# A change to a kernel

A Trainium2 kernel in Tile for eight cores. Each change is traced through the code before it is run; then its result is given, and at the end why.

## The inputs

From the reference program:

~~~python
kernel_name = 'mk_recurrent_d1_jaxref_r8_89405d'
_drawn_inputs = setup_float32
def setup_float32(seed: int=0):
    np.random.seed(seed)
    _w = jnp.asarray
    def _L0_attn_setup():
        import jax, jax.numpy as jnp
        import numpy as np
        D = 128
        H = 16
        DH = D // H
        key = jax.random.key(0)
        ks = jax.random.split(key, 7)
        s = 0.02
        return {'z': jax.random.normal(ks[0], (8, 128, D), dtype=jnp.float32), 'ln_w': jnp.ones((D,), dtype=jnp.float32), 'ln_b': jnp.zeros((D,), dtype=jnp.float32), 'W_qkv': jax.random.normal(ks[1], (D, 3 * D), dtype=jnp.float32) * s, 'b_qkv': jnp.zeros((3 * D,), dtype=jnp.float32), 'W_proj': jax.random.normal(ks[2], (D, D), dtype=jnp.float32) * s, 'b_proj': jnp.zeros((D,), dtype=jnp.float32)}
    _L0_attn_in = _L0_attn_setup()
    def _L0_ffn_setup():
        import jax, jax.numpy as jnp
        import numpy as np
        from jax import lax
        D = 128
        H = 512
        E = 8
        TOPK = 2
        key = jax.random.key(0)
        ks = jax.random.split(key, 7)
        s = 0.02
        return {'x': jax.random.normal(ks[0], (2, 256, D), dtype=jnp.float32), 'W1': jax.random.normal(ks[1], (E, D, H), dtype=jnp.float32) * s, 'b1': jnp.zeros((E, H), dtype=jnp.float32), 'W2': jax.random.normal(ks[2], (E, H, D), dtype=jnp.float32) * s, 'b2': jnp.zeros((E, D), dtype=jnp.float32), 'Wr': jax.random.normal(ks[3], (D, E), dtype=jnp.float32) * s, 'br': jnp.zeros((E,), dtype=jnp.float32)}
    _L0_ffn_in = _L0_ffn_setup()
    _d = {'L0_attn_z': _L0_attn_in['z'], 'L0_attn_ln_w': _L0_attn_in['ln_w'], 'L0_attn_ln_b': _L0_attn_in['ln_b'], 'L0_attn_W_qkv': _L0_attn_in['W_qkv'], 'L0_attn_b_qkv': _L0_attn_in['b_qkv'], 'L0_attn_W_proj': _L0_attn_in['W_proj'], 'L0_attn_b_proj': _L0_attn_in['b_proj'], 'L0_ffn_W1': _L0_ffn_in['W1'], 'L0_ffn_b1': _L0_ffn_in['b1'], 'L0_ffn_W2': _L0_ffn_in['W2'], 'L0_ffn_b2': _L0_ffn_in['b2'], 'L0_ffn_Wr': _L0_ffn_in['Wr'], 'L0_ffn_br': _L0_ffn_in['br']}
    _x0 = _d['L0_attn_z']
    _d['L0_attn_z'] = jax.random.normal(jax.random.fold_in(jax.random.key(0), 1), (4, 1024, 128), dtype=_x0.dtype)
    del _x0
    return _d
def setup_float32(seed=0):
    import zlib
    import numpy as np
    out = dict(_drawn_inputs(seed))
    spreads = {'L0_attn_ln_w': (1.0, 0.6),
     'L0_attn_ln_b': (0.0, 0.8),
     'L0_attn_b_qkv': (0.0, 0.8),
     'L0_attn_b_proj': (0.0, 0.8),
     'L0_ffn_b1': (0.0, 0.8),
     'L0_ffn_b2': (0.0, 0.1),
     'L0_ffn_br': (0.0, 0.1)}
    factors = {'L0_attn_W_qkv': 8.0, 'L0_attn_W_proj': 8.0, 'L0_ffn_W1': 2.961, 'L0_ffn_W2': 2.671}
    for name, (base, spread) in spreads.items():
        noise = np.random.default_rng([zlib.crc32(name.encode()), seed]).standard_normal(out[name].shape)
        drawn = base * np.exp(spread * noise) if base else spread * noise
        out[name] = jnp.asarray(drawn.astype(out[name].dtype))
    for name, factor in factors.items():
        out[name] = (out[name] * factor).astype(out[name].dtype)
    return out
def setup_inputs():
    return {k: jnp.asarray(v).astype(jnp.bfloat16) for k, v in setup_float32(0).items()}
~~~

## The kernel

This version passes the check below.

~~~python
import math
from contextlib import ExitStack
import concourse.bass as bass
import concourse.tile as tile
from concourse import mybir
from concourse.libnrt import (
    PhysicalAddress,
    get_dma_mask_from_physical,
    logical_to_physical_core_id,
)
FP32 = mybir.dt.float32
BF16 = mybir.dt.bfloat16
I32 = mybir.dt.int32
I16 = mybir.dt.int16
ACT = mybir.ActivationFunctionType
ALU = mybir.AluOpType
AX = mybir.AxisListType
P = 128
D = 128
H = 16
DH = 8
E = 8
HID = 512
EPS = 1e-5
LOG2E = 1.4426950408889634
QSCALE = 128.0 * LOG2E / math.sqrt(DH)
EXP_SCALE = math.log(2.0) / 128.0
EXP_STEPS = (0, 43, 85)
EXP_W = (331 / 1024, 259.5 / 1024, 206 / 1024)
EXP_BIAS = 127 * 128
DEN_LO = 1e-30
DEN_HI = 1e33
def plan(prm, pool_from=10.0, njobs=64):
    ACT, DVH, FILL, HALF, USE, SW = 0.904, 0.6, 0.262, 0.131, 0.131, 0.109
    NE = njobs // 8
    t = {"pe": 0.0, "act": 0.0, "dve": 0.0, "pool": pool_from}
    ev = []
    afree, dfree = [0.0, 0.0], [0.0, 0.0]
    nxt = 0
    dj, dh = None, 0
    ready, use_cnt, used, seen = [], 0, {}, set()
    alloc, avfree, ot, extra = [], {}, {}, {}
    dq = []
    mode = "f"
    summed = summed2 = False
    def on(e, start, dur, what):
        s = max(t[e], start)
        t[e] = s + dur
        ev.append((s, len(ev), e, what))
        return s + dur
    def flush(limit):
        while dq:
            dq.sort(key=lambda x: x[0])
            if max(t["dve"], dq[0][0]) >= limit:
                break
            r, d, w, after = dq.pop(0)
            after(on("dve", r, d, w))
    def av_ok(g):
        if g in alloc:
            return True
        if alloc and alloc[-1] != g - 1:
            return False
        return len(alloc) < 2 or avfree.get(alloc[-2], 1e9) <= now
    while use_cnt < njobs:
        now = t["pe"]
        flush(now)
        ready.sort(key=lambda r: r[2])
        cand = [r for r in ready if r[0] <= now and av_ok(r[2] // 8)
                and (r[1] == 0 or (r[2] // 8, r[2] % 2) in used)]
        fills = []
        ia = min(range(2), key=lambda i: afree[i])
        idv = min(range(2), key=lambda i: dfree[i])
        if dj is not None:
            if dfree[idv] <= now:
                fills.append((t["dve"], "d"))
        elif nxt < njobs - prm["tail"] and dfree[idv] <= now:
            k = nxt
            dveload = t["dve"] + sum(x[1] for x in dq)
            if (k // 8, k % 2) in seen and dveload - now < prm["dslack"]:
                fills.append((t["dve"] + 0.0, "d"))
        if nxt < njobs and afree[ia] <= now:
            fills.append((t["act"] - prm["abias"], "a"))
        if not summed and all(ot.get(g, 1e9) <= now for g in range(4)) and dfree[idv] <= now and dj is None:
            fills.append((now + 0.3, "s"))
        fills.sort()
        urgent = fills and fills[0][0] - now < prm["urg"]
        do = None
        if mode == "u":
            do = "use" if cand and not urgent else ("fill" if fills else ("use" if cand else None))
        else:
            if fills:
                do = "fill"
            elif cand:
                nf = min([x for x in afree + dfree if x > now] or [1e9])
                if len(cand) >= prm["batch"] or nf - now > prm["wait"]:
                    do = "use"
        if do is None:
            if not summed2 and nxt == njobs and dj is None and ot.get(NE - 2, 1e9) <= now:
                do = "sum2"
            elif extra.get("turn", 1e9) <= now:
                do = "turn"
            elif extra.get("proj", 1e9) <= now:
                do = "proj"
        if do == "fill":
            kind = fills[0][1]
            sw = SW if mode == "u" else 0
            mode = "f"
            if kind == "a":
                k = nxt
                nxt += 1
                seen.add((k // 8, k % 2))
                e = on("pe", now, FILL + sw, ("fill", k, ia))
                a = on("act", e + 0.2, ACT, ("act", k))
                afree[ia] = a + 0.1
                ready.append([a + 0.1, 0, k, 1])
            elif kind == "d":
                if dj is None:
                    dj, dh = nxt, 0
                    nxt += 1
                e = on("pe", now, HALF + sw, ("half", dj, dh, idv))
                flush(max(t["dve"], e + 0.2))
                d = on("dve", e + 0.2, DVH, ("dve", dj, dh))
                dfree[idv] = d + 0.1
                dh += 1
                if dh == 2:
                    k = dj
                    dj = None
                    done = []
                    cell = {"n": 0, "t": 0}
                    def fin(x, k=k, cell=cell):
                        cell["n"] += 1
                        cell["t"] = max(cell["t"], x)
                        if cell["n"] == 2:
                            ready.append([cell["t"] + 0.1, 1, k, 3])
                    for i in (2, 1):
                        p = max(t["pool"], d + 0.155) + 1.003
                        if p - d < prm["plim"] and (i == 2 or prm["both"]):
                            fin(on("pool", d + 0.155, 1.003, ("copy", k, i)))
                        else:
                            dq.append((d, 0.335, ("copy", k, i), fin))
            else:
                e = on("pe", now, 0.8 + sw, ("sum", idv))
                summed = True
                def after(x, idv=idv):
                    dfree[idv] = x + 0.1
                    extra["turn"] = x + 0.1
                dfree[idv] = 1e9
                dq.append((e + 0.2, 0.67, ("sumact",), after))
        elif do == "use":
            r = cand[0]
            ready.remove(r)
            k, g = r[2], r[2] // 8
            if g not in alloc:
                alloc.append(g)
            sw = SW if mode != "u" else 0
            mode = "u"
            e = on("pe", now, USE * r[3] + sw, ("use", k))
            used[(g, k % 2)] = 1
            used[g] = used.get(g, 0) + 1
            use_cnt += 1
            if used[g] == 8 and g != NE - 1:
                def after(x, g=g):
                    avfree[g] = x + 0.1
                    ot[g] = x + 0.1
                dq.append((e + 0.2, 0.6, ("av", g), after))
        elif do == "sum2":
            summed2 = True
            mode = "f"
            on("pe", now, 0.6, ("sum2", idv))
        elif do == "turn":
            extra.pop("turn")
            mode = "f"
            e = on("pe", now, 0.25, ("turn",))
            dq.append((e + 0.2, 0.36, ("onT",), lambda x: extra.__setitem__("proj", x + 0.1)))
        elif do == "proj":
            extra.pop("proj")
            mode = "f"
            e = on("pe", now, 0.25, ("proj",))
            dq.append((e + 0.2, 0.75, ("combine",), lambda x: None))
        else:
            times = [r[0] for r in ready] + afree + dfree + list(avfree.values()) + list(ot.values()) + list(extra.values())
            times += [t["dve"]]
            times = [x for x in times if now < x < 1e8]
            if dq:
                times.append(max(t["dve"], min(x[0] for x in dq)) + 1e-3)
                times = [x for x in times if x > now]
            if not times:
                flush(1e9)
                raise RuntimeError(("stuck", now, nxt, use_cnt, dj))
            t["pe"] = min(times)
            flush(t["pe"] + 1e-6)
    flush(1e9)
    return sorted(ev)
POOL_FROM = 14.0
GATE_AT = 5.0
PLAN = dict(batch=3, urg=0.2, wait=0.4, dslack=1.8, abias=0.3, plim=2.5, both=1, tail=4)
def input_shard_spec():
    return {"L0_attn_z": (("core_a", "core_b"), None, None)}
def kernel(tc, ins, outs):
    nc = tc.nc
    out = outs[0]
    z = ins["L0_attn_z"]
    ET = mybir.EngineType
    pid = nc.sync.partition_id()
    half = nc.sync.snap(pid % 2)
    off_own = half * 512
    off_oth = 512 - half * 512
    ctx = ExitStack()
    order_ctx = ExitStack()
    order_ctx.enter_context(tc.manual_schedule(engines={ET.PE, ET.Activation, ET.DVE, ET.Pool}))
    const = ctx.enter_context(tc.tile_pool(name="const", bufs=1))
    work = ctx.enter_context(tc.tile_pool(name="work", bufs=2))
    ptp = ctx.enter_context(tc.tile_pool(name="ptp", bufs=9))
    utp = ctx.enter_context(tc.tile_pool(name="utp", bufs=6))
    ywp = ctx.enter_context(tc.tile_pool(name="ywp", bufs=4))
    htp = ctx.enter_context(tc.tile_pool(name="htp", bufs=10))
    psS = ctx.enter_context(tc.tile_pool(name="psS", bufs=2, space=bass.MemoryType.PSUM))
    psH = ctx.enter_context(tc.tile_pool(name="psH", bufs=1, space=bass.MemoryType.PSUM))
    psA = ctx.enter_context(tc.tile_pool(name="psA", bufs=2, space=bass.MemoryType.PSUM))
    hh = psH.tile([P, 2, 512], FP32, name="hh", tag="H")
    hslot = hh[:].rearrange("p j (s c) -> p j s c", s=2)
    bank = [0]
    def next_bank():
        bank[0] ^= 1
        return hh[:, bank[0], :]
    xall = const.tile([P, 8, D], BF16, name="xall")
    w1raw = const.tile([P, E, HID], BF16, name="w1raw")
    w1last = const.tile([P, E, HID], BF16, name="w1last")
    w1 = const.tile([P, E, HID], BF16, name="w1")
    w2 = const.tile([P, E, 4, D], BF16, name="w2")
    wqkv = const.tile([P, 3 * D], BF16, name="wqkv")
    wp = const.tile([P, D], BF16, name="wp")
    wr = const.tile([P, E], BF16, name="wr")
    b2 = const.tile([E, D], BF16, name="b2")
    lnw = const.tile([P, 1], BF16, name="lnw")
    lnb = const.tile([P, 1], BF16, name="lnb")
    bv = const.tile([P, 1], BF16, name="bv")
    bqk = const.tile([1, 2 * D], BF16, name="bqk")
    bpb = const.tile([P, D], BF16, name="bpb")
    brb = const.tile([P, E], BF16, name="brb")
    W1 = ins["L0_ffn_W1"]
    W2 = ins["L0_ffn_W2"]
    row = lambda ap: ap.rearrange("(o c) -> o c", o=1)
    col = lambda ap: ap.rearrange("(p o) -> p o", o=1)
    nc.sync.dma_start(out=xall[:, 0:4, :], in_=z[0, bass.ds(off_own, 512), :].rearrange("(p n) d -> p n d", n=4))
    nc.sync.dma_start(out=xall[:, 4:8, :], in_=z[0, bass.ds(off_oth, 512), :].rearrange("(p n) d -> p n d", n=4))
    def load_w1(eng, e0, e1):
        eng.dma_start(out=w1raw[:, e0:e1, :], in_=W1[e0:e1].rearrange("e d h -> d e h"))
        eng.dma_start(out=w1last[0:127, e0:e1, :],
                      in_=W1[e0:e1, 127, :].rearrange("(o e) h -> o e h", o=1).broadcast_to([127, e1 - e0, HID]))
    def load_w2(eng, e0, e1):
        eng.dma_start(out=w2[:, e0:e1], in_=W2[e0:e1].rearrange("e (p c) d -> p e c d", c=4))
    nc.scalar.preload_act_table(ACT.Sqrt)
    nc.scalar.dma_start(out=wr[:], in_=ins["L0_ffn_Wr"][:, :])
    nc.scalar.dma_start(out=brb[:], in_=row(ins["L0_ffn_br"]).broadcast_to([P, E]))
    nc.scalar.dma_start(out=lnw[:], in_=col(ins["L0_attn_ln_w"]))
    nc.scalar.dma_start(out=lnb[:], in_=col(ins["L0_attn_ln_b"]))
    nc.scalar.dma_start(out=bqk[:], in_=row(ins["L0_attn_b_qkv"][0:2 * D]))
    load_w1(nc.sync, 0, 2)
    nc.sync.dma_start(out=w1[127:128], in_=ins["L0_ffn_b1"].rearrange("(o e) h -> o e h", o=1))
    nc.sync.dma_start(out=wqkv[:], in_=ins["L0_attn_W_qkv"][:, :])
    load_w1(nc.sync, 2, 4)
    nc.sync.dma_start(out=b2[:], in_=ins["L0_ffn_b2"][:, :])
    load_w2(nc.sync, 0, 4)
    load_w1(nc.sync, 4, 6)
    load_w1(nc.sync, 6, 8)
    load_w2(nc.sync, 4, 8)
    nc.sync.dma_start(out=wp[:], in_=ins["L0_attn_W_proj"][:, :])
    nc.sync.dma_start(out=bv[:], in_=col(ins["L0_attn_b_qkv"][2 * D:3 * D]))
    nc.sync.dma_start(out=bpb[:], in_=row(ins["L0_attn_b_proj"]).broadcast_to([P, D]))
    def zeros(shape, name, eng=None):
        n = math.prod(shape[1:])
        t = const.tile([shape[0], n // 2], FP32, name=name)
        (eng or nc.gpsimd).memset(t[:], 0.0)
        return t[:].bitcast(BF16)
    warm = const.tile([P, 512], BF16, name="warm")
    nc.vector.memset(warm[:], 0.0)
    vaugs = [nc_v.rearrange("p (c h r) -> p c h r", c=8, h=H)
             for nc_v in [zeros([P, 8 * H * 32], "vaug0", nc.vector)]]
    ident = zeros([P, P], "ident")
    nc.gpsimd.affine_select(out=ident, in_=ident, compare_op=ALU.not_equal, fill=1.0,
                            base=0, pattern=[[-1, P]], channel_multiplier=1)
    xn = const.tile([P, 4, D], BF16, name="xn")
    nc.gpsimd.memset(xn[:, :, 127:128], 1.0)
    mhalf = const.tile([P, 4], FP32, name="mhalf")
    nc.gpsimd.memset(mhalf[:], -0.5)
    wqp = zeros([P, 256], "wqp").rearrange("p (t b r) -> p t b r", t=2, b=8)
    wkp = zeros([P, 256], "wkp").rearrange("p (t b r) -> p t b r", t=2, b=8)
    bqp = zeros([1, 256], "bqp").rearrange("p (t b r) -> p t b r", t=2, b=8)
    bkp = zeros([1, 256], "bkp").rearrange("p (t b r) -> p t b r", t=2, b=8)
    nc.gpsimd.memset(bkp[:, :, :, 8:9], 1.0)
    one = const.tile([1, 1], BF16, name="one")
    nc.gpsimd.memset(one[:], 1.0)
    onesb = const.tile([P, P], BF16, name="onesb")
    nc.gpsimd.memset(onesb[:], 1.0)
    sel = zeros([P, P], "sel")
    blk = const.tile([P, 8], FP32, name="blk")
    nc.vector.tensor_reduce(out=blk[:], in_=ident.rearrange("p (b r) -> p b r", b=8), axis=AX.X, op=ALU.add)
    nc.vector.tensor_scalar(out=sel.rearrange("p (b r) -> p b r", b=8)[:, :, 8], in0=blk[:], scalar1=-0.5, scalar2=None,
                            op0=ALU.mult)
    qmask = const.tile([P, 4], FP32, name="qmask")
    nc.vector.tensor_add(qmask[:], blk[:, 0:4], blk[:, 4:8])
    sel18 = const.tile([P, 2, 9], BF16, name="sel18")
    idq = ident.rearrange("p (jj ci r) -> p jj ci r", jj=2, ci=2)
    nc.gpsimd.tensor_add(sel18[:], idq[:, :, 0, 0:9], idq[:, :, 1, 0:9])
    vaug = vaugs[0]
    for i in range(len(EXP_W)):
        vaugs.append(const.tile([P, 8, H, 9], BF16, name=f"vaug{i + 1}"))
    nc.gpsimd.memset(vaug[:, :, :, 8:9], 1.0)
    zp = const.tile([P, 8, D], BF16, name="zp")
    xnT = const.tile([P, 512], BF16, name="xnT")
    xT = const.tile([P, 512], BF16, name="xT")
    znT = const.tile([P, 1024], BF16, name="znT")
    lnw32 = const.tile([P, 2], FP32, name="lnw32")
    rst = const.tile([P, 2, 8], FP32, name="rst")
    mv = const.tile([P, 8, 2], FP32, name="mv")
    vv = const.tile([P, 2, 8], FP32, name="vv")
    mean = mv[:, :, 0]
    bn = const.tile([P, 8, 6], FP32, name="bn")
    sq = const.tile([P, 2, 4], FP32, name="sq")
    def stats(n0, n1):
        for n in range(n0, n1):
            nc.vector.bn_stats(out=bn[:, n, :], in_=xall[:, n, :])
    def aggr(n0, n1):
        for n in range(n0, n1):
            nc.vector.bn_aggr(out=mv[:, n, :], in_=bn[:, n, :])
        nc.vector.tensor_scalar(out=vv[:, 0, n0:n1], in0=mv[:, n0:n1, 1], scalar1=EPS, scalar2=None, op0=ALU.add)
        nc.vector.tensor_scalar(out=vv[:, 1, n0:n1], in0=mv[:, n0:n1, 1], scalar1=1.0 + EPS, scalar2=EPS * EPS,
                                op0=ALU.mult, op1=ALU.add)
    def w1_less_last(eng, e0, e1):
        eng.tensor_sub(w1[0:127, e0:e1, :], w1raw[0:127, e0:e1, :], w1last[0:127, e0:e1, :])
    def apply(n):
        nc.vector.tensor_scalar(out=zp[:, n, :], in0=xall[:, n, :], scalar1=mv[:, n, 0:1],
                                scalar2=rst[:, 1, n:n + 1], op0=ALU.subtract, op1=ALU.mult)
    def transpose4(src, n0):
        tp = psA.tile([P, 512], BF16, name="tp", tag="av")
        for n in range(4):
            nc.tensor.transpose(tp[:, n * P:(n + 1) * P], src[:, n0 + n, :], ident)
        return tp
    def warm_up(n):
        ps = next_bank()
        for _ in range(n):
            nc.tensor.matmul(ps, lhsT=warm[:, 0:P], rhs=warm[:], start=True, stop=True)
    warm_up(8)
    tpx = transpose4(xall, 0)
    warm_up(8)
    stats(0, 4)
    aggr(0, 4)
    nc.scalar.activation(sq[:], vv[:, :, 0:4], ACT.Sqrt)
    nc.scalar.preload_act_table(ACT.Gelu)
    stats(4, 6)
    nc.vector.reciprocal(rst[:, :, 0:4], sq[:])
    for n in range(4):
        nc.vector.tensor_scalar(
            out=xn[:, n, 0:127], in0=xall[:, n, 0:127], scalar1=mv[:, n, 0:1],
            scalar2=rst[:, 0, n:n + 1], op0=ALU.subtract, op1=ALU.mult)
    tp = psA.tile([P, 512], BF16, name="tp", tag="av")
    for n in range(4):
        nc.tensor.transpose(tp[:, n * P:(n + 1) * P], xn[:, n, :], ident)
    bcol = const.tile([P, 4], FP32, name="bcol")
    swr = const.tile([P, E], FP32, name="swr")
    lg = const.tile([P, 4, E], FP32, name="lg")
    wts = const.tile([P, 4, E], FP32, name="wts")
    wtb = const.tile([P, 4, E], BF16, name="wtb")
    wT = const.tile([E, 512], BF16, name="wT")
    yacc = const.tile([P, 4, D], FP32, name="yacc")
    qp = const.tile([P, 2, 4, 512], BF16, name="qp")
    kp = const.tile([P, 2, 1024], BF16, name="kp")
    w1v = w1[:].rearrange("p e (h c) -> p e c h", c=4)
    def zn_half(hf):
        tp = transpose4(zp, hf * 4)
        nc.vector.tensor_scalar(out=znT[:, hf * 512:(hf + 1) * 512], in0=tp[:], scalar1=lnw32[:, 0:1],
                                scalar2=lnw32[:, 1:2], op0=ALU.mult, op1=ALU.add)
    def router():
        nc.vector.tensor_copy(swr[:], rps[:, 4, :])
        yield
        per_tok = lambda ap: ap.broadcast_to([P, 4, E])
        per_exp = lambda t: t[:].rearrange("p (o e) -> p o e", o=1).broadcast_to([P, 4, E])
        nc.vector.tensor_mul(lg[:], per_exp(swr), per_tok(mv[:, 0:4, 0:1]))
        yield
        nc.vector.tensor_sub(lg[:], rps[:, 0:4, :], lg[:])
        yield
        nc.vector.tensor_mul(lg[:], lg[:], per_tok(rst[:, 0, 0:4].rearrange("p (n o) -> p n o", o=1)))
        yield
        nc.vector.tensor_add(lg[:], lg[:], per_exp(brb))
        yield
        top8 = work.tile([P, 4, 8], FP32, name="top8", tag="top8")
        for n in range(4):
            nc.vector.max(out=top8[:, n, :], in_=lg[:, n, :])
        msk = work.tile([P, 4, E], FP32, name="msk", tag="msk")
        ex = work.tile([P, 4, E], FP32, name="ex", tag="ex")
        yield
        nc.vector.tensor_sub(ex[:], lg[:], top8[:, :, 0:1].broadcast_to([P, 4, E]))
        nc.vector.tensor_tensor(out=msk[:], in0=lg[:], in1=top8[:, :, 1:2].broadcast_to([P, 4, E]), op=ALU.is_ge)
        th = work.tile([P, 4, E], FP32, name="th", tag="th")
        nc.scalar.activation(th[:], ex[:], ACT.Tanh, scale=0.5)
        yield
        yield
        yield
        dn = work.tile([P, 4, E], FP32, name="dn", tag="dn")
        nc.vector.tensor_scalar(out=dn[:], in0=th[:], scalar1=-1.0, scalar2=1.0, op0=ALU.mult, op1=ALU.add)
        yield
        nc.vector.reciprocal(dn[:], dn[:])
        yield
        nc.vector.scalar_tensor_tensor(out=ex[:], in0=th[:], scalar=1.0, in1=dn[:], op0=ALU.add, op1=ALU.mult)
        yield
        nc.vector.tensor_mul(ex[:], ex[:], msk[:])
        yield
        rsum = work.tile([P, 4], FP32, name="rsum", tag="rsum")
        nc.vector.tensor_reduce(out=rsum[:], in_=ex[:], axis=AX.X, op=ALU.add)
        yield
        nc.vector.reciprocal(rsum[:], rsum[:])
        yield
        nc.vector.tensor_mul(wts[:], ex[:], rsum[:].rearrange("p (n o) -> p n o", o=1).broadcast_to([P, 4, E]))
    def b2_term():
        nc.vector.tensor_copy(wtb[:], wts[:])
        tp2 = psA.tile([E, 512], BF16, name="tp2", tag="av")
        for n in range(4):
            nc.tensor.transpose(tp2[:, n * P:(n + 1) * P], wtb[:, n, :], ident)
        nc.vector.tensor_copy(wT[:], tp2[:])
        yps = psA.tile([P, 4, D], FP32, name="yps", tag="av")
        for n in range(4):
            nc.tensor.matmul(yps[:, n, :], lhsT=wT[:, n * P:(n + 1) * P], rhs=b2[:], start=(n == 0), stop=True,
                             skip_group_check=True)
        yw = ywp.tile([P, 4, D], FP32, name="yw", tag="yw")
        nc.vector.tensor_copy(yw[:], yps[:])
        nc.gpsimd.tensor_add(yacc[:], yacc[:], yw[:])
    def qk_bias():
        bcol_ps = psA.tile([P, 4], FP32, name="bcol_ps", tag="av")
        for i, (bp_) in enumerate((bqp, bkp)):
            for g in range(2):
                nc.tensor.matmul(bcol_ps[:, i * 2 + g:i * 2 + g + 1], lhsT=bp_[:, g].rearrange("p b r -> p (b r)"),
                                 rhs=one[:], start=True, stop=True)
        nc.vector.tensor_copy(bcol[:], bcol_ps[:])
    class Gelu:
        def __init__(self, e, cp, hts):
            self.e, self.cp, self.hts = e, cp, hts
            self.lag = 1
        def fill(self):
            self.ps = psS.tile([P, 1024], FP32, name="hp", tag="S")
            for ci in range(2):
                c = self.cp * 2 + ci
                sl = self.ps[:, ci * 512:(ci + 1) * 512]
                nc.tensor.matmul(sl, lhsT=w1v[:, self.e, c, :], rhs=xnT[:], start=True, stop=True)
        def act(self):
            ht = htp.tile([P, 1024], BF16, name="ht", tag="ht")
            nc.scalar.activation(ht[:], self.ps[:], ACT.Gelu)
            self.hts[self.cp] = ht
        def use(self):
            if self.cp == 0:
                return
            e, hts = self.e, self.hts
            yps = psA.tile([P, 4, D], FP32, name="yps", tag="av")
            for n in range(4):
                for c in range(4):
                    nc.tensor.matmul(yps[:, n, :],
                                     lhsT=hts[c // 2][:, (c % 2) * 512 + n * P:(c % 2) * 512 + (n + 1) * P],
                                     rhs=w2[:, e, c, :], start=(n == 0 and c == 0), stop=(c == 3),
                                     skip_group_check=True)
            yw = ywp.tile([P, 4, D], FP32, name="yw", tag="yw") if e else yacc
            nc.vector.tensor_mul(yw[:], yps[:], wts[:, :, e:e + 1].broadcast_to([P, 4, D]))
            if e:
                nc.gpsimd.tensor_add(yacc[:], yacc[:], yw[:])
            if e == 1:
                b2_term()
    def k_job(t):
        for i in range(2):
            ps = next_bank()
            nc.tensor.matmul(ps, lhsT=wkp[:, t].rearrange("p b r -> p (b r)"), rhs=znT[:, i * 512:(i + 1) * 512],
                             start=True, stop=True)
            nc.vector.tensor_scalar(out=kp[:, t, i * 512:(i + 1) * 512], in0=ps, scalar1=bcol[:, 2 + t:3 + t],
                                    scalar2=None, op0=ALU.add)
    def q_job(t):
        ps = next_bank()
        nc.tensor.matmul(ps, lhsT=wqp[:, t].rearrange("p b r -> p (b r)"), rhs=znT[:, 0:512], start=True, stop=False,
                         skip_group_check=True)
        qs = work.tile([P, 512], BF16, name="qs", tag="qs")
        nc.scalar.activation(qs[:], ps, ACT.Square, bias=bcol[:, t:t + 1])
        nc.tensor.matmul(ps, lhsT=sel, rhs=qs[:], start=False, stop=True, skip_group_check=True)
        qf = work.tile([P, 512], BF16, name="qf", tag="qf")
        nc.vector.tensor_scalar(out=qf[:], in0=ps, scalar1=bcol[:, t:t + 1], scalar2=QSCALE, op0=ALU.add, op1=ALU.mult)
        for i in range(4):
            (nc.gpsimd if i % 2 else nc.vector).tensor_scalar(
                out=qp[:, t, i, :], in0=qf[:], scalar1=qmask[:, i:i + 1], scalar2=1.0, op0=ALU.mult, op1=ALU.mult)
    def v_job(i):
        ps = next_bank()
        for c in range(4):
            nc.tensor.matmul(ps[:, c * P:(c + 1) * P], lhsT=znT[:, (4 * i + c) * P:(4 * i + c + 1) * P],
                             rhs=wqkv[:, 256:384], start=(c == 0), stop=True, skip_group_check=True)
        nc.vector.tensor_copy(vaug[:, 4 * i:4 * i + 4, :, 0:8], ps.rearrange("p (c h r) -> p c h r", c=4, h=H))
        if i == 1:
            for n, w in enumerate(EXP_W):
                nc.gpsimd.tensor_scalar(out=vaugs[n + 1][:], in0=vaug[:, :, :, 0:9], scalar1=w, scalar2=1.0,
                                        op0=ALU.mult, op1=ALU.mult)
    class Att:
        def __init__(self, qt, rden):
            self.qt, self.rden = qt, rden
            self.av = {}
            self.left = {}
            self.ot = const.tile([P, 4, 2, 256], BF16, name="ot", tag="ot")
        def jobs(self, qb):
            return [ExpJob(self, qb, g, cp, hp) for g in range(4) for cp in range(4) for hp in range(2)]
    def head(g, hp):
        return g // 2 * 8 + g % 2 * 2 + hp
    class ExpJob:
        def __init__(self, att, qb, g, cp, hp):
            self.att, self.qb, self.g, self.cp, self.hp = att, qb, g, cp, hp
            self.t, self.i = g // 2, g % 2 * 2 + hp
        def scores(self, out, ci):
            c = self.cp * 2 + ci
            for jj in range(2):
                r = 64 * jj
                nc.tensor.matmul(out(jj), lhsT=kp[r:r + 64, self.t, c * P:(c + 1) * P],
                                 rhs=self.att.qt[r:r + 64, self.t, self.i, self.qb * 256:(self.qb + 1) * 256],
                                 start=True, stop=True)
        def fill(self):
            self.ps = psS.tile([P, 2, 2, 256], FP32, name="S", tag="S")
            for ci in range(2):
                self.scores(lambda jj: self.ps[:, jj, ci, :], ci)
        def act(self):
            pt = ptp.tile([P, 2, 2, 256], BF16, name="pt", tag="pt")
            nc.scalar.activation(pt[:], self.ps[:], ACT.Exp, scale=EXP_SCALE)
            self.terms = [(vaug, pt)]
        def half(self, ci, slot):
            self.ph = {**getattr(self, "ph", {}), ci: hslot[:, :, slot, :]}
            self.scores(lambda jj: hslot[:, jj, slot, :], ci)
        def dve(self, ci):
            if ci == 0:
                self.u = utp.tile([P, 3, 2, 2, 256], I16, name="u", tag="u")
                self.terms = [(vaugs[i + 1][:], self.u[:, i].bitcast(BF16)) for i in range(3)]
            nc.vector.tensor_scalar(out=self.u[:, 0, :, ci], in0=self.ph[ci], scalar1=EXP_BIAS, scalar2=0.0, op0=ALU.add,
                                    op1=ALU.max)
        def copy(self, i, engine):
            if engine == "pool":
                nc.gpsimd.tensor_scalar(out=self.u[:, i], in0=self.u[:, 0], scalar1=1.0, scalar2=float(EXP_STEPS[i]),
                                        op0=ALU.mult, op1=ALU.add)
            else:
                nc.vector.tensor_scalar(out=self.u[:, i], in0=self.u[:, 0], scalar1=float(EXP_STEPS[i]), scalar2=None,
                                        op0=ALU.add)
        def use(self):
            att, cp, hp, g = self.att, self.cp, self.hp, self.g
            key = (self.qb, g)
            start = key not in att.av
            if start:
                att.av[key] = psA.tile([P, 2, 256], FP32, name="av", tag="av")
                att.left[key] = 8
            av = att.av[key]
            for t, (v, p) in enumerate(self.terms):
                for jj in range(2):
                    h = self.t * 8 + jj * 4 + self.i
                    for ci in range(2):
                        r = 32 * (jj * 2 + ci)
                        nc.tensor.matmul(av[r:r + v.shape[-1], hp, :], lhsT=v[:, cp * 2 + ci, h, :], rhs=p[:, jj, ci, :],
                                         start=(start and t == 0), stop=True, skip_group_check=True)
            att.left[key] -= 1
        def out(self):
            att, g, av = self.att, self.g, self.att.av[self.qb, self.g]
            assert att.left[self.qb, g] == 0
            if self.qb == 1 and g == 3:
                nc.scalar.copy(att.ot[:, g, 0], av[:, 0])
                nc.vector.tensor_copy(att.ot[:, g, 1], av[:, 1])
            else:
                nc.vector.tensor_copy(att.ot[:, g], av[:])
    class SumJob:
        def __init__(self, att, qb):
            self.att, self.qb = att, qb
            self.started = set()
        def alloc(self, slot):
            self.ps = hslot[:, :, slot, 0:H * 9].rearrange("p n (h r) -> p n h r", h=H)
        def sums(self, gs):
            for n in range(2):
                for g in gs:
                    for hp in range(2):
                        nc.tensor.matmul(self.ps[:, n, head(g, hp):head(g, hp) + 5:4, :],
                                         lhsT=self.att.ot[:, g, hp, n * P:(n + 1) * P],
                                         rhs=sel18[:].rearrange("p h r -> p (h r)"), start=n not in self.started, stop=True,
                                         skip_group_check=True)
                        self.started.add(n)
        def fill(self, slot):
            self.alloc(slot)
            self.sums(range(4))
        def act(self):
            rd = self.att.rden
            n0 = self.qb * 2
            nc.vector.reciprocal(rd[:, n0:n0 + 2, :], self.ps[:, :, :, 8])
            self.on = work.tile([P, 2, D], BF16, name="on", tag="on")
            for n in range(2):
                nc.vector.tensor_tensor(out=self.on[:, n].rearrange("p (h r) -> p h r", h=H), in0=self.ps[:, n, :, 0:8],
                                        in1=rd[:, n0 + n].rearrange("p (h o) -> p h o", o=1).broadcast_to([P, H, 8]),
                                        op=ALU.mult)
        def use(self):
            pass
        def turn(self):
            self.tp = psA.tile([P, 256], BF16, name="tp", tag="av")
            self.onT = work.tile([P, 256], BF16, name="onT", tag="onT")
            for n in range(2):
                nc.tensor.transpose(self.tp[:, n * P:(n + 1) * P], self.on[:, n, :], ident)
        def back(self, eng):
            for n in range(2):
                sl = slice(n * P, (n + 1) * P)
                (nc.scalar.copy if eng == "act" else nc.vector.tensor_copy)(self.onT[:, sl], self.tp[:, sl])
        def project(self):
            self.fps = psA.tile([P, 2, D], FP32, name="fps", tag="av")
            for n in range(2):
                nc.tensor.matmul(self.fps[:, n, :], lhsT=self.onT[:, n * P:(n + 1) * P], rhs=wp[:], start=(n == 0),
                                 stop=True, skip_group_check=True)
        def combine(self):
            tmp = work.tile([P, 2, D], FP32, name="tmp", tag="tmp")
            s = slice(self.qb * 2, self.qb * 2 + 2)
            nc.vector.tensor_mul(tmp[:], self.fps[:], gate[:, s])
            nc.vector.tensor_add(mine[:, s], tmp[:], base[:, s])
    crow = const.tile([P, D], FP32, name="crow")
    gate = const.tile([P, 4, D], FP32, name="gate")
    base = const.tile([P, 4, D], FP32, name="base")
    nm = const.tile([P, 4], FP32, name="nm")
    mine = const.tile([P, 4, D], BF16, name="mine")
    def make_crow():
        cps = psA.tile([P, D], FP32, name="cps", tag="av")
        nc.tensor.matmul(cps[:], lhsT=bv[:].broadcast_to([P, P]), rhs=wp[:], start=True, stop=True)
        nc.vector.tensor_add(crow[:], cps[:], bpb[:])
    def make_base():
        nc.vector.scalar_tensor_tensor(out=nm[:], in0=mv[:, 0:4, 0], scalar=-1.0, in1=rst[:, 0, 0:4], op0=ALU.mult,
                                       op1=ALU.mult)
        for n in range(4):
            nc.gpsimd.tensor_scalar(out=base[:, n, :], in0=xall[:, n, :], scalar1=rst[:, 0, n:n + 1],
                                    scalar2=nm[:, n:n + 1], op0=ALU.mult, op1=ALU.add)
        nc.gpsimd.tensor_add(base[:], base[:], crow[:].rearrange("p (o d) -> p o d", o=1).broadcast_to([P, 4, D]))
    def make_gate():
        nc.scalar.activation(gate[:], yacc[:], ACT.Tanh, scale=0.5)
        nc.gpsimd.tensor_scalar(out=gate[:], in0=gate[:], scalar1=0.5, scalar2=0.5, op0=ALU.mult, op1=ALU.add)
        nc.gpsimd.tensor_mul(gate[:], gate[:], yacc[:])
        nc.gpsimd.tensor_mul(base[:], base[:], gate[:])
        nc.gpsimd.tensor_add(base[:], base[:], xall[:, 0:4, :])
    rden = const.tile([P, 4, H], FP32, name="rden")
    att = Att(qp, rden)
    gelus = [Gelu(e, cp, hts) for e, hts in enumerate([{} for _ in range(E)]) for cp in range(2)]
    def setup():
        nc.gpsimd.tensor_copy(wqp[:, :, :, 0:8], wqkv[:, 0:128].rearrange("p (t b r) -> p t b r", t=2, b=8))
        nc.gpsimd.tensor_copy(wkp[:, :, :, 0:8], wqkv[:, 128:256].rearrange("p (t b r) -> p t b r", t=2, b=8))
        nc.gpsimd.tensor_copy(bqp[:, :, :, 0:8], bqk[:, 0:128].rearrange("p (t b r) -> p t b r", t=2, b=8))
        nc.gpsimd.tensor_copy(bkp[:, :, :, 0:8], bqk[:, 128:256].rearrange("p (t b r) -> p t b r", t=2, b=8))
        for e in range(4, E):
            w1_less_last(nc.gpsimd, e, e + 1)
    nc.scalar.copy(xT[:], tpx[:])
    rps = psA.tile([P, 5, E], FP32, name="rps", tag="av")
    for n in range(4):
        nc.tensor.matmul(rps[:, n, :], lhsT=xT[:, n * P:(n + 1) * P], rhs=wr[:], start=True, stop=True)
    nc.tensor.matmul(rps[:, 4, :], lhsT=onesb[:], rhs=wr[:], start=True, stop=True)
    w1_less_last(nc.vector, 0, 1)
    stats(6, 8)
    after = nc.vector.tensor_copy(xnT[:], tp[:])
    aggr(4, 8)
    w1_less_last(nc.vector, 1, 2)
    pow_ = nc.gpsimd.tensor_tensor(out=rst[:, 1, 4:8], in0=vv[:, 1, 4:8], in1=mhalf[:], op=ALU.pow)
    setup()
    fill_ins = [lambda: w1_less_last(nc.vector, 2, 3)]
    fill_ins += [lambda n=n: apply(n) for n in range(4)]
    fill_ins += [lambda: nc.vector.tensor_copy(lnw32[:, 0:1], lnw[:]), lambda: nc.vector.tensor_copy(lnw32[:, 1:2], lnb[:])]
    fill_ins += [lambda n=n: apply(n) for n in range(4, 7)]
    fill_ins += [lambda: zn_half(0), lambda: apply(7), qk_bias, lambda: w1_less_last(nc.vector, 3, 4), lambda: zn_half(1)]
    order_ctx.close()
    gelus[0].fill()
    gelus[1].fill()
    order_ctx.enter_context(tc.manual_schedule(engines={ET.DVE}))
    for _ in router():
        if fill_ins:
            fill_ins.pop(0)()
    for f in fill_ins:
        f()
    order_ctx.close()
    sides = {1: [lambda: v_job(0)], 2: [lambda: v_job(1)], 3: [lambda: k_job(0)], 5: [lambda: q_job(0)], 7: [lambda: k_job(1)],
             9: [lambda: q_job(1)]}
    for k, job in enumerate(gelus):
        job.act()
        if k + 2 < len(gelus):
            gelus[k + 2].fill()
        for f in sides.get(k, ()):
            f()
        if k % 2 == 0 and k:
            gelus[k - 1].use()
    make_crow()
    gelus[-1].use()
    s0 = SumJob(att, 0)
    s1 = SumJob(att, 1)
    jobs = att.jobs(0) + att.jobs(1)
    pe_ctx = ExitStack()
    pe_ctx.enter_context(tc.manual_schedule(engines={ET.PE, ET.Activation, ET.DVE, ET.Pool}))
    make_base()
    gated = False
    for start, _, engine, (kind, *a) in plan(PLAN, POOL_FROM):
        if start > GATE_AT and not gated:
            make_gate()
            gated = True
        if kind in ("fill", "act", "use"):
            getattr(jobs[a[0]], kind)()
        elif kind == "half":
            jobs[a[0]].half(*a[1:])
        elif kind == "dve":
            jobs[a[0]].dve(a[1])
        elif kind == "copy":
            jobs[a[0]].copy(a[1], engine)
        elif kind == "av":
            jobs[a[0] * 8].out()
        elif kind == "sum":
            s0.fill(a[0])
        elif kind == "sum2":
            s1.alloc(a[0])
            s1.sums(range(3))
        else:
            {"sumact": s0.act, "turn": s0.turn, "onT": lambda: s0.back("dve"), "proj": s0.project,
             "combine": s0.combine}[kind]()
    jobs[-1].out()
    pe_ctx.close()
    s1.sums([3])
    s1.act()
    s1.turn()
    s1.back("act")
    s1.project()
    ok = const.tile([P, 4 * H], FP32, name="ok")
    rsmall = rden[:].rearrange("p n h -> p (n h)")
    nbadp = const.tile([P, 1], FP32, name="nbadp")
    nc.vector.tensor_scalar(out=ok[:], in0=rsmall, scalar1=1.0 / DEN_HI, scalar2=None, op0=ALU.is_ge)
    nc.vector.scalar_tensor_tensor(out=ok[:], in0=rsmall, scalar=1.0 / DEN_LO, in1=ok[:], op0=ALU.is_le, op1=ALU.mult)
    nc.vector.tensor_reduce(out=nbadp[:], in_=ok[:], axis=AX.X, op=ALU.min)
    badb = const.tile([P, 1], BF16, name="badb")
    nc.vector.tensor_scalar(out=badb[:], in0=nbadp[:], scalar1=-1.0, scalar2=1.0, op0=ALU.mult, op1=ALU.add)
    bps = psS.tile([1, 1], FP32, name="bps", tag="S")
    nc.tensor.matmul(bps[:], lhsT=badb[:], rhs=onesb[:, 0:1], start=True, stop=True)
    s1.combine()
    badi = const.tile([1, 1], I32, name="badi")
    nc.vector.tensor_copy(badi[:], bps[:])
    nbad = nc.values_load(badi[:], engines=[ET.PE, ET.Activation, ET.DVE], min_val=0, max_val=P)
    with tc.If(nbad != 0):
        smax = const.tile([P, 4, 2, P], BF16, name="smax")
        qm = const.tile([P, 2, 4, 512], BF16, name="qm")
        rden2 = const.tile([P, 4, H], FP32, name="rden2")
        noshift = const.tile([P, 1], FP32, name="noshift")
        nc.vector.memset(smax[:], 0.0)
        shr = psA.tile([P, 1], FP32, name="shr", tag="av")
        nc.tensor.matmul(shr[:], lhsT=sel, rhs=onesb[:, 0:1], start=True, stop=True)
        nc.vector.tensor_scalar(out=noshift[:], in0=shr[:], scalar1=0.0, scalar2=None, op0=ALU.is_equal)
        nc.vector.tensor_scalar(out=qm[:].rearrange("p t i c -> p (t i c)"), in0=qp[:].rearrange("p t i c -> p (t i c)"),
                                scalar1=noshift[:, 0:1], scalar2=None, op0=ALU.mult)
        for n in range(4):
            for t in range(2):
                for b in range(8):
                    r = b // 4 * 64
                    sp = psS.tile([P, 1024], FP32, name="sp", tag="S")
                    for i in range(2):
                        nc.tensor.matmul(sp[:, i * 512:(i + 1) * 512], lhsT=qm[r:r + 64, t, b % 4, n * P:(n + 1) * P],
                                         rhs=kp[r:r + 64, t, i * 512:(i + 1) * 512], start=True, stop=True)
                    mx = work.tile([P, 1], FP32, name="mx", tag="mx")
                    nc.vector.tensor_reduce(out=mx[:], in_=sp[:], axis=AX.X, op=ALU.max)
                    nc.vector.tensor_scalar(out=smax[:, n, t, 16 * b + 8:16 * b + 9], in0=mx[:], scalar1=-1.0,
                                            scalar2=None, op0=ALU.mult)
        for t in range(2):
            tp = psA.tile([P, 512], BF16, name="tp", tag="av")
            for n in range(4):
                nc.tensor.transpose(tp[:, n * P:(n + 1) * P], smax[:, n, t, :], ident)
            for i in range(4):
                nc.vector.scalar_tensor_tensor(out=qm[:, t, i, :], in0=tp[:], scalar=qmask[:, i:i + 1], in1=qm[:, t, i, :],
                                               op0=ALU.mult, op1=ALU.add)
        att2 = Att(qm, rden2)
        for qb in range(2):
            for job in att2.jobs(qb):
                job.fill()
                job.act()
                job.use()
                if att2.left[qb, job.g] == 0:
                    job.out()
            s2 = SumJob(att2, qb)
            s2.fill(0)
            s2.act()
            s2.turn()
            s2.back("dve")
            s2.project()
            s2.combine()
    every = [const.tile([P, 7, 2, D], BF16, name=f"every{i}") for i in range(2)]
    with tc.collective(replica_groups=[list(range(8))], shared_outs=[e[:] for e in every], sems=2) as cc:
        for arm in tc.SwitchCoreId([ET.Pool], n=256):
            r = arm.logical % 8
            phys = logical_to_physical_core_id(arm.logical - r, arm.node_id_4, trn_type="TRN2")
            pa = PhysicalAddress.from_phys(phys)
            if r == 0:
                cc.wait_entry_barrier(synchronizes=[e[:] for e in every])
                for i in range(2):
                    cc.wait_inc(cc.sems[i], 7 * 8, acquire=[every[i][:]])
            else:
                mask = get_dma_mask_from_physical(arm.pa.phys, phys)
                m8 = 0
                for b in range(16):
                    if mask >> b & 1 and bin(m8).count("1") < 8:
                        m8 |= 1 << b
                for i in range(2):
                    cc.remote_dma(every[i][:, r - 1], mine[:, 2 * i:2 * i + 2], remote_sem=cc.sems[i], pid=pa.pnc,
                                  routing_id=pa.rid, dma_engine_mask=m8)
    ov = out.rearrange("b s d -> (b s) d").rearrange("(r p n) d -> p r n d", r=8, p=P, n=4)
    with tc.If(nc.sync.snap(pid) == 0):
        nc.sync.dma_start(out=ov[:, 0], in_=mine[:])
        for i in range(2):
            nc.sync.dma_start(out=ov[:, 1:8, 2 * i:2 * i + 2], in_=every[i][:])
    ctx.close()
~~~

## The check

Each version is built for the chip and then run in the instruction-level simulator with its race detector on. The run must end, and the outputs must be finite and agree with the reference within bounds. A version can fail by a data race, a semaphore race, a deadlock, NaN or inf, wrong values, a read of memory that it has not written, or a refusal by the build. The simulator fills memory that was never written with NaN and refuses most reads of bytes that still belong to an earlier tile. Tile gives a tile its slot at its first write; tiles of one tag take their slots in the order in which the code first writes them, while other ready work may be reordered; a deadlock over slots is found when the kernel is built.

## Change 1, to the kernel above

~~~diff
--- before.py
+++ after.py
@@ -31,7 +31,7 @@
 DEN_LO = 1e-30
 DEN_HI = 1e33
 def plan(prm, pool_from=10.0, njobs=64):
-    ACT, DVH, FILL, HALF, USE, SW = 0.904, 0.6, 0.262, 0.131, 0.131, 0.109
+    ACT, DVH, FILL, HALF, USE, SW = 0.904, 0.66, 0.262, 0.131, 0.131, 0.109
     NE = njobs // 8
     t = {"pe": 0.0, "act": 0.0, "dve": 0.0, "pool": pool_from}
     ev = []
@@ -97,9 +97,9 @@
         if do is None:
             if not summed2 and nxt == njobs and dj is None and ot.get(NE - 2, 1e9) <= now:
                 do = "sum2"
-            elif extra.get("turn", 1e9) <= now:
+            elif extra.get("turn", 1e9) <= now and dj is None and dfree[idv] <= now:
                 do = "turn"
-            elif extra.get("proj", 1e9) <= now:
+            elif extra.get("proj", 1e9) <= now and dj is None and dfree[idv] <= now:
                 do = "proj"
         if do == "fill":
             kind = fills[0][1]
@@ -170,13 +170,20 @@
         elif do == "turn":
             extra.pop("turn")
             mode = "f"
-            e = on("pe", now, 0.25, ("turn",))
-            dq.append((e + 0.2, 0.36, ("onT",), lambda x: extra.__setitem__("proj", x + 0.1)))
+            e = on("pe", now, 0.25, ("turn", idv))
+            def after(x, idv=idv):
+                dfree[idv] = x + 0.1
+                extra["proj"] = x + 0.1
+            dfree[idv] = 1e9
+            dq.append((e + 0.2, 0.36, ("onT",), after))
         elif do == "proj":
             extra.pop("proj")
             mode = "f"
-            e = on("pe", now, 0.25, ("proj",))
-            dq.append((e + 0.2, 0.75, ("combine",), lambda x: None))
+            e = on("pe", now, 0.25, ("proj", idv))
+            def after(x, idv=idv):
+                dfree[idv] = x + 0.1
+            dfree[idv] = 1e9
+            dq.append((e + 0.2, 0.75, ("combine",), after))
         else:
             times = [r[0] for r in ready] + afree + dfree + list(avfree.values()) + list(ot.values()) + list(extra.values())
             times += [t["dve"]]
@@ -193,7 +200,7 @@
     return sorted(ev)
 POOL_FROM = 14.0
 GATE_AT = 5.0
-PLAN = dict(batch=3, urg=0.2, wait=0.4, dslack=1.8, abias=0.3, plim=2.5, both=1, tail=4)
+PLAN = dict(batch=4, urg=0.6, wait=0.2, dslack=1.2, abias=0, plim=2.5, both=1, tail=2)
 def input_shard_spec():
     return {"L0_attn_z": (("core_a", "core_b"), None, None)}
 def kernel(tc, ins, outs):
@@ -528,8 +535,9 @@
             if ci == 0:
                 self.u = utp.tile([P, 3, 2, 2, 256], I16, name="u", tag="u")
                 self.terms = [(vaugs[i + 1][:], self.u[:, i].bitcast(BF16)) for i in range(3)]
-            nc.vector.tensor_scalar(out=self.u[:, 0, :, ci], in0=self.ph[ci], scalar1=EXP_BIAS, scalar2=0.0, op0=ALU.add,
-                                    op1=ALU.max)
+            for jj in range(2):
+                nc.vector.tensor_scalar(out=self.u[:, 0, jj, ci], in0=self.ph[ci][:, jj], scalar1=EXP_BIAS, scalar2=0.0,
+                                        op0=ALU.add, op1=ALU.max)
         def copy(self, i, engine):
             if engine == "pool":
                 nc.gpsimd.tensor_scalar(out=self.u[:, i], in0=self.u[:, 0], scalar1=1.0, scalar2=float(EXP_STEPS[i]),
@@ -582,7 +590,8 @@
         def act(self):
             rd = self.att.rden
             n0 = self.qb * 2
-            nc.vector.reciprocal(rd[:, n0:n0 + 2, :], self.ps[:, :, :, 8])
+            for n in range(2):
+                nc.vector.reciprocal(rd[:, n0 + n, :], self.ps[:, n, :, 8])
             self.on = work.tile([P, 2, D], BF16, name="on", tag="on")
             for n in range(2):
                 nc.vector.tensor_tensor(out=self.on[:, n].rearrange("p (h r) -> p h r", h=H), in0=self.ps[:, n, :, 0:8],
@@ -590,8 +599,8 @@
                                         op=ALU.mult)
         def use(self):
             pass
-        def turn(self):
-            self.tp = psA.tile([P, 256], BF16, name="tp", tag="av")
+        def turn(self, slot):
+            self.tp = hslot[:, 0, slot, 0:128].bitcast(BF16)
             self.onT = work.tile([P, 256], BF16, name="onT", tag="onT")
             for n in range(2):
                 nc.tensor.transpose(self.tp[:, n * P:(n + 1) * P], self.on[:, n, :], ident)
@@ -599,15 +608,15 @@
             for n in range(2):
                 sl = slice(n * P, (n + 1) * P)
                 (nc.scalar.copy if eng == "act" else nc.vector.tensor_copy)(self.onT[:, sl], self.tp[:, sl])
-        def project(self):
-            self.fps = psA.tile([P, 2, D], FP32, name="fps", tag="av")
+        def project(self, slot):
+            self.fps = hslot[:, 0, slot, :].rearrange("p (n d) -> p n d", n=2)
             for n in range(2):
                 nc.tensor.matmul(self.fps[:, n, :], lhsT=self.onT[:, n * P:(n + 1) * P], rhs=wp[:], start=(n == 0),
                                  stop=True, skip_group_check=True)
         def combine(self):
             tmp = work.tile([P, 2, D], FP32, name="tmp", tag="tmp")
             s = slice(self.qb * 2, self.qb * 2 + 2)
-            nc.vector.tensor_mul(tmp[:], self.fps[:], gate[:, s])
+            nc.vector.tensor_mul(tmp[:], self.fps, gate[:, s])
             nc.vector.tensor_add(mine[:, s], tmp[:], base[:, s])
     crow = const.tile([P, D], FP32, name="crow")
     gate = const.tile([P, 4, D], FP32, name="gate")
@@ -708,14 +717,14 @@
             s1.sums(range(3))
         else:
             {"sumact": s0.act, "turn": s0.turn, "onT": lambda: s0.back("dve"), "proj": s0.project,
-             "combine": s0.combine}[kind]()
+             "combine": s0.combine}[kind](*a)
     jobs[-1].out()
     pe_ctx.close()
     s1.sums([3])
     s1.act()
-    s1.turn()
+    s1.turn(0)
     s1.back("act")
-    s1.project()
+    s1.project(1)
     ok = const.tile([P, 4 * H], FP32, name="ok")
     rsmall = rden[:].rearrange("p n h -> p (n h)")
     nbadp = const.tile([P, 1], FP32, name="nbadp")
@@ -771,9 +780,9 @@
             s2 = SumJob(att2, qb)
             s2.fill(0)
             s2.act()
-            s2.turn()
+            s2.turn(0)
             s2.back("dve")
-            s2.project()
+            s2.project(1)
             s2.combine()
     every = [const.tile([P, 7, 2, D], BF16, name=f"every{i}") for i in range(2)]
     with tc.collective(replica_groups=[list(range(8))], shared_outs=[e[:] for e in every], sems=2) as cc:
~~~

### Trace

1. The diff, in order.
 - `DVH` 0.6→0.66: planner's DVE half cost.
 - `turn`/`proj` planning also requires `dj is None and dfree[idv] <= now`.
 - Both events carry `idv`, set `dfree[idv] = 1e9`, and release the slot in `after`.
 - `PLAN` gets new constants.
 - `dve()` is split over `jj`, one PSUM bank each.
 - The reciprocal is split over `n`.
 - `turn(slot)` and `project(slot)` move from `psA` tag "av" to views of `hh`.
 - `combine` reads `self.fps` directly, and the dispatcher passes `*a`.
 - The tail and fallback call `turn(0)` and `project(1)`.

2. PSUM space. `psS` holds 2 x 4096 B = 4 banks, `psH` 4096 B = 2 banks, `psA` 2 x 2048 B = 2 banks, 8 in all. No tile is added. `hslot[:, j, s, :]` is 256 fp32 (1024 B), half of bank j of `hh`.

3. Shapes of the new views. `hslot[:, 0, slot, 0:128].bitcast(BF16)` is 512 B, so [128,256] bf16. The transposes fill 0:128 and 128:256 with the dtype of `on`, BF16, as a transpose must. Pairs are even, at unit step and 4-byte aligned, so each element lands where addressed. `fps` is 256 fp32 split as n=2, d=128, matching `gate[:, s]` and `tmp`. It is already an AP, hence the dropped `[:]`. Each output stays in bank 0.

4. The split DVE ops. `self.ph[ci][:, jj]` is [128,256], as is `self.u[:, 0, jj, ci]`; jj=0 and 1 with ci=0 and 1 cover all four blocks before `copy` reads `self.u[:, 0]`. The reciprocal writes `rd[:, n0 + n, :]`, 16 values, from `ps[:, n, :, 8]`, also 16; n=0,1 cover the former range. One PSUM input each, so legal on VectorE.

5. Dispatcher arguments. Tuples are `("sumact",)`, `("turn", idv)`, `("onT",)`, `("proj", idv)`, `("combine",)`. `kind, *a` gives `a=[]` or `[idv]`, which agrees with `turn(self, slot)`, `project(self, slot)` and the argumentless others.

6. Does `start` in a shared bank spoil a neighbour? The Trainium skill's PSUM page says `first_mm` clears bits, not data, over the bank and written quadrants. In `project`, n=0 starts and clears bank 0; n=1 then finds clear bits and overwrites. A half in the other slot uses single start=True matmuls, whose data survive. A bf16 transpose also clears only bits. In `s1`, `sums(range(3))` starts once per bank; `sums([3])` later writes disjoint columns. A `proj` between them in the other slot sets bits only on its own columns, so those writes still overwrite. Nothing accumulates across a clear.

7. Can PE write bank 0 while DVE reads it? The same two-engine sharing exists between halves in slots 0 and 1. All views belong to the one tile `hh`, so dependencies are tracked bank by bank and two engines in one bank are serialized. The DVE split by `jj` only narrows each hold to one bank. Closed by that tracking.

8. Emission order for slots. A slot's next writer must be emitted after its last reader.
 - `turn` sets `dfree[idv] = 1e9`; `after` restores x+0.1 from the end of `onT`. Any `half` choosing the slot starts later, so it sorts later.
 - `proj` likewise holds until `combine`.
 - `sum` keeps its hold until `sumact`.
 - `proj` becomes available at x+0.1 after `onT`, so `self.onT` is written first.

9. The exception is `sum2`: `on("pe", now, 0.6, ("sum2", idv))` leaves `dfree[idv]` unchanged. If `turn` or `proj` came after it, `idv` could be the same slot and overwrite columns of `s1.ps` before `s1.act`, giving wrong values. Does that order arise?
 - `sum2` needs `nxt == njobs`, `dj is None` and `ot[6]`.
 - `turn` needs `ot[0..3]`, the sum, and 0.67 of DVE: job counts near 36 to 42.
 - It then needs a moment with no fill or use chosen, no open DVE job, and a free slot.
 - With `(k // 8, k % 2) in seen` required, DVE cannot begin k=40, 41, 48, 49, 56 or 57; PE waits for ACT (0.904 a job) there while the slots drain.
 - k=62 and 63 are ACT-only by `tail=2`.
 
 Roughly, one ACT period needs about 0.39 of PE for the ACT job, about 0.33 for the DVE share and some switches, so idle moments exist. `turn` to `proj` takes about 0.25+0.2+0.36+0.1 = 0.9, far shorter than the 20-odd jobs between the first sum and `nxt == 64`. Probably both precede `sum2`; the full schedule is not computed here, so the place remains open but unlikely.

10. `sum2` and an unread half: both slots would have to hold halves whose DVE op has not started. The last DVE job is at most 61; jobs 62 and 63 must be filled on ACT first, which takes about the time of the two 0.66 halves. `ot[6]` is itself timed on the DVE queue. Overlap with the earliest-freed slot is improbable.

11. Does the planner end? While idle, `times` includes `dfree`, `extra` and queue heads, and `turn` blocked by `dj` resolves since a free slot offers "d". The last ACT fill takes over 1.2 before its use, so idle time exists for `sum2`. A missing `proj` would leave `mine[:, 0:2]` unwritten, but step 9's windows make that unlikely too.

12. Pool deadlocks under manual order. `psA` loses `tp` and `fps`, leaving `av` gated by `avfree`, whose `out` is emitted before the third group. `utp` has 6 slots: a DVE job costs at least 1.32, so six unused would mean about 8 of lag. `batch=4` only delays use while the next free buffer is within 0.2. `ptp`'s 9 at 0.904 is similarly far off.

13. Tail: `s1.sums([3])` writes `ps` and `s1.act()` reads it, then `turn(0)` writes bank 0; if `ps` sits in slot 0, its reads precede by the dependency through `on`. `back` reads slot 0, and `project(1)` writes slot 1, also after `act` through `onT`. `s0.combine` read its own `fps` earlier in traced order on the same tile. The fallback does `fill(0)`, `act`, `turn(0)`, `project(1)` by the same chain.

14. Weighing. Every new operand is legal, and all new accesses lie within a tile whose order is tracked. The riskiest is `turn`/`proj` sharing `hh` with `s1.ps`, because `sum2` does not reserve its slot; the early ACT-only windows and the `dfree[idv] = 1e9` holds should put both before it. Forecast: a pass, with wrong values as the main alternative.

Verdict before the run: it passes the check (chance of passing: 75 in 100).

### Result

The version passed the check.

## Why change 1 passed

A near version deadlocked:

~~~text
concourse.bass_interp.DeadlockException: Deadlock detected!
Tile av_1343 (needed by I-1344, InstMatmult from kernel.py::554) is waiting for a slot of tag 'av' (without tag= or offset=, a tile's tag is its name) of pool 'psA' (bufs=2); all of that tag's slots are held by av_1216, tp_1321.
If the tiles on a line above must be live at the same time, raise bufs= for their tag or give some of them another tag.
Core 0, ins I-1345, InstMatmult from kernel.py::554 deadlocked waiting for instruction I-1344, InstMatmult from kernel.py::554 to start in instruction I-1345
[cut]
~~~

From that version to this one (the hunks that bear on the fault; 2 others are left out):

~~~diff
--- before.py
+++ after.py
@@ -98,7 +98,7 @@
             if not summed2 and nxt == njobs and dj is None and ot.get(NE - 2, 1e9) <= now:
                 do = "sum2"
-            elif extra.get("turn", 1e9) <= now:
+            elif extra.get("turn", 1e9) <= now and dj is None and dfree[idv] <= now:
                 do = "turn"
-            elif extra.get("proj", 1e9) <= now:
+            elif extra.get("proj", 1e9) <= now and dj is None and dfree[idv] <= now:
                 do = "proj"
         if do == "fill":
@@ -171,11 +171,18 @@
             extra.pop("turn")
             mode = "f"
-            e = on("pe", now, 0.25, ("turn",))
-            dq.append((e + 0.2, 0.36, ("onT",), lambda x: extra.__setitem__("proj", x + 0.1)))
+            e = on("pe", now, 0.25, ("turn", idv))
+            def after(x, idv=idv):
+                dfree[idv] = x + 0.1
+                extra["proj"] = x + 0.1
+            dfree[idv] = 1e9
+            dq.append((e + 0.2, 0.36, ("onT",), after))
         elif do == "proj":
             extra.pop("proj")
             mode = "f"
-            e = on("pe", now, 0.25, ("proj",))
-            dq.append((e + 0.2, 0.75, ("combine",), lambda x: None))
+            e = on("pe", now, 0.25, ("proj", idv))
+            def after(x, idv=idv):
+                dfree[idv] = x + 0.1
+            dfree[idv] = 1e9
+            dq.append((e + 0.2, 0.75, ("combine",), after))
         else:
             times = [r[0] for r in ready] + afree + dfree + list(avfree.values()) + list(ot.values()) + list(extra.values())
@@ -593,6 +600,6 @@
         def use(self):
             pass
-        def turn(self):
-            self.tp = psA.tile([P, 256], BF16, name="tp", tag="av")
+        def turn(self, slot):
+            self.tp = hslot[:, 0, slot, 0:128].bitcast(BF16)
             self.onT = work.tile([P, 256], BF16, name="onT", tag="onT")
             for n in range(2):
@@ -602,6 +609,6 @@
                 sl = slice(n * P, (n + 1) * P)
                 (nc.scalar.copy if eng == "act" else nc.vector.tensor_copy)(self.onT[:, sl], self.tp[:, sl])
-        def project(self):
-            self.fps = psA.tile([P, 2, D], FP32, name="fps", tag="av")
+        def project(self, slot):
+            self.fps = hslot[:, 0, slot, :].rearrange("p (n d) -> p n d", n=2)
             for n in range(2):
                 nc.tensor.matmul(self.fps[:, n, :], lhsT=self.onT[:, n * P:(n + 1) * P], rhs=wp[:], start=(n == 0),
@@ -711,12 +718,12 @@
         else:
             {"sumact": s0.act, "turn": s0.turn, "onT": lambda: s0.back("dve"), "proj": s0.project,
-             "combine": s0.combine}[kind]()
+             "combine": s0.combine}[kind](*a)
     jobs[-1].out()
     pe_ctx.close()
     s1.sums([3])
     s1.act()
-    s1.turn()
+    s1.turn(0)
     s1.back("act")
-    s1.project()
+    s1.project(1)
     ok = const.tile([P, 4 * H], FP32, name="ok")
     rsmall = rden[:].rearrange("p n h -> p (n h)")
~~~

The easiest place to break was the tag "av" of `psA`, two slots, with PE, Activation, DVE and Pool under `manual_schedule`. In the near version `turn` wrote `psA.tile([P, 256], BF16, name="tp", tag="av")`, while the planner's `av_ok` counts only attention groups in `alloc` and `avfree`; it did not know that `tp` held a slot. The message shows this: `av_1343` waits while `av_1216` and `tp_1321` hold both slots, and the matmuls behind it wait in PE's order. Likely the `onT` copies that would free `tp_1321`, or the `out()` that would free `av_1216`, stand in a fixed order behind work that needs the blocked matmuls; the cut message does not show that link.

Here `self.tp = hslot[:, 0, slot, 0:128].bitcast(BF16)` and `self.fps = hslot[:, 0, slot, :]` ask for no "av" slot. The planner now accounts for the space they do use: `dj is None and dfree[idv] <= now` before, and `dfree[idv] = 1e9` until `after`. In the starting kernel the same `psA` tiles stood; presumably its planned order (other `PLAN` constants and `DVH`) kept them clear. The rule, two live tiles per tag with `bufs=2`, is in the message.

On a chip. No chip run of this version is shown, and a pass in the simulator leaves that open.

The trace in hindsight. The forecast was right. Step 12 decided it: "`psA` loses `tp` and `fps`, leaving `av` gated by `avfree`"; steps 3, 5 and 8 close the replacement views.

Step 11 goes too far in "so idle time exists for `sum2`": the 1.2 is right as a lower bound (0.2 + 0.904 + 0.1 = 1.204 from the end of PE's fill), but other uses may fill that time on PE. The pass settles that `sum2` was planned, since `s1.sums([3])` needs `self.ps`, which for `s1` only the `sum2` event sets. Step 10's "both slots would have to hold halves" leaves out the case in which `turn` or `proj` holds one slot at 1e9, so that one unread half is enough.

Step 9 and step 10 rested on estimates of the plan, as step 9 admits: `sum2` leaves `dfree[idv]` unchanged. The pass settles that the simulated order gave right values; other planner constants are not run with these views. Step 12's lag figures for `utp` and `ptp` are estimates too, and the pass shows no deadlock there.

To carry over. When a planner fixes the order of several engines, check that every tile taking a slot of a limited tag is counted by the planner's own free-slot model; when such a tile moves into a shared buffer, check that the planner holds that region until its last reader.
